# A change to a kernel

A Trainium2 kernel in Tile. Each change is traced through the code before it is run; then its result is given, and at the end why.

## The inputs

From the reference program:

~~~python
kernel_name = 'mk_gnn_preln_d1_gnn_r8_e6f850'
def setup_inputs(seed: int=0):
    np.random.seed(seed)
    _w = jnp.asarray
    def _rec_inputs():
        import jax
        import jax.numpy as jnp
        _gk = jax.random.key(seed)
        x = -0.000202 + 1 * jax.random.normal(jax.random.fold_in(_gk, 1), (12500, 128), jnp.float32)
        _s = jax.random.randint(jax.random.fold_in(_gk, 2), (200000,), 0, 12500, jnp.int32)
        _d = jax.random.randint(jax.random.fold_in(_gk, 3), (200000,), 0, 12500, jnp.int32)
        _loop = jnp.arange(12500, dtype=jnp.int32)
        src = jnp.concatenate([_s, _d, _loop])
        dst = jnp.concatenate([_d, _s, _loop])
        _o = jnp.argsort(dst, stable=True)
        src = src[_o]
        dst = dst[_o]
        edge_attr_20 = -8.62073e-06 + 0.999901 * jax.random.normal(jax.random.fold_in(_gk, 12), (412500, 20), jnp.float32)
        edge_weight = jax.random.uniform(jax.random.fold_in(_gk, 13), (412500,), jnp.float32, 0.0, 0.999999)
        return (x, src, dst, edge_attr_20, edge_weight)
    x, src, dst, edge_attr_20, edge_weight = _rec_inputs()
    def _L0_gnn_setup():
        import jax, jax.numpy as jnp
        import numpy as np
        N_ATOMS = 6250
        N_EDGES = 200000
        N_ATOM_BASIS = 128
        N_RBF = 20
        N_FILTERS = 128
        LOG2 = 0.6931471805599453
        def ssp(x):
            return jax.nn.softplus(x) - LOG2
        key = jax.random.key(seed)
        ks = jax.random.split(key, 16)
        x = jax.random.normal(ks[0], (N_ATOMS, N_ATOM_BASIS), dtype=jnp.float32)
        f_ij = jax.random.normal(ks[1], (N_EDGES, N_RBF), dtype=jnp.float32)
        rcut_ij = jax.random.uniform(ks[2], (N_EDGES,), dtype=jnp.float32)
        idx_i = jnp.sort(jax.random.randint(ks[3], (N_EDGES,), 0, N_ATOMS))
        idx_j = jax.random.randint(ks[4], (N_EDGES,), 0, N_ATOMS)
        s = lambda fi: 1.0 / np.sqrt(fi)
        W_in2f = jax.random.normal(ks[5], (N_ATOM_BASIS, N_FILTERS), dtype=jnp.float32) * s(N_ATOM_BASIS)
        W_f1 = jax.random.normal(ks[6], (N_RBF, N_FILTERS), dtype=jnp.float32) * s(N_RBF)
        b_f1 = jnp.zeros((N_FILTERS,), dtype=jnp.float32)
        W_f2 = jax.random.normal(ks[7], (N_FILTERS, N_FILTERS), dtype=jnp.float32) * s(N_FILTERS)
        b_f2 = jnp.zeros((N_FILTERS,), dtype=jnp.float32)
        W_o1 = jax.random.normal(ks[8], (N_FILTERS, N_ATOM_BASIS), dtype=jnp.float32) * s(N_FILTERS)
        b_o1 = jnp.zeros((N_ATOM_BASIS,), dtype=jnp.float32)
        W_o2 = jax.random.normal(ks[9], (N_ATOM_BASIS, N_ATOM_BASIS), dtype=jnp.float32) * s(N_ATOM_BASIS)
        b_o2 = jnp.zeros((N_ATOM_BASIS,), dtype=jnp.float32)
        return {'x': x, 'f_ij': f_ij, 'rcut_ij': rcut_ij, 'idx_i': idx_i, 'idx_j': idx_j, 'W_in2f': W_in2f, 'W_f1': W_f1, 'b_f1': b_f1, 'W_f2': W_f2, 'b_f2': b_f2, 'W_o1': W_o1, 'b_o1': b_o1, 'W_o2': W_o2, 'b_o2': b_o2}
    _L0_gnn_all = _L0_gnn_setup()
    _L0_gnn_in = {k: v for k, v in _L0_gnn_all.items() if k in ('W_in2f', 'W_f1', 'b_f1', 'W_f2', 'b_f2', 'W_o1', 'b_o1', 'W_o2', 'b_o2')}
    del _L0_gnn_all
    return {'x': x, 'src': src, 'dst': dst, 'edge_attr_20': edge_attr_20, 'edge_weight': edge_weight, 'L0_gnn_W_in2f': _L0_gnn_in['W_in2f'], 'L0_gnn_W_f1': _L0_gnn_in['W_f1'], 'L0_gnn_b_f1': _L0_gnn_in['b_f1'], 'L0_gnn_W_f2': _L0_gnn_in['W_f2'], 'L0_gnn_b_f2': _L0_gnn_in['b_f2'], 'L0_gnn_W_o1': _L0_gnn_in['W_o1'], 'L0_gnn_b_o1': _L0_gnn_in['b_o1'], 'L0_gnn_W_o2': _L0_gnn_in['W_o2'], 'L0_gnn_b_o2': _L0_gnn_in['b_o2']}
~~~

## The kernel

This version passes the check below. Parts that the changes do not touch are left out, as marked.

~~~python
import itertools
import math
from contextlib import ExitStack
import concourse.bass as bass
import concourse.tile as tile
from concourse import mybir
from concourse.ap import dram_disjoint_views
from concourse.masks import make_identity
from concourse._compat import with_exitstack
F32 = mybir.dt.float32
BF16 = mybir.dt.bfloat16
F16 = mybir.dt.float16
I32 = mybir.dt.int32
AF = mybir.ActivationFunctionType
ALU = mybir.AluOpType
PSUM = bass.MemoryType.PSUM
P = 128
TG = 16
# ... lines 19 to 25 stand in the diff
BG = 8
ZR = 8
ZN = 1
WR = 32
UT = 7
# ... lines 31 to 46 stand in the diff
    return -(-a // b)
def sequence(n_edges):
    permuted = SORTED
    n = NPG + ceil_div(n_edges - NPG * NCHUNK * WIN, NCHUNK * CH)
    off, size = [], []
    e = 0
    for g in range(n):
        for _ in range(NCHUNK):
            w = WIN if g in permuted else CH
            off.append(min(e, n_edges))
            size.append(max(0, min(w, n_edges - e)))
            e += w
    return permuted, n, off, size
@with_exitstack
def gnn_kernel(
    ctx: ExitStack,
    tc: tile.TileContext,
    x: bass.AP,
    src_t: bass.AP,
    dst_t: bass.AP,
    dst_c: bass.AP,
    rcut_t: bass.AP,
    f_t: bass.AP,
    src_n: bass.AP,
# ... lines 71 to 85 left out
):
# ... lines 87 to 90 left out
    NT = NG * TG
    NW = NPG * NCHUNK
    assert D == P and src_n.shape == (P, NT) and max(SETS) * NCHUNK <= P
    NTILE = ceil_div(N, P)
    SUMT = ceil_div(N + P, P)
    parts = next(n for n in range(3, SUMT + 1) if SUMT % n == 0)
    NCH = sum(n > 0 for n in size)
    ends_at = [sum(SEGS[:i + 1]) for i in range(len(SEGS))]
# ... lines 99 to 115 left out
    place_of = {s: k for k, s in enumerate(steps)}
    def step_of(chunk):
        return place_of[divmod(chunk, NCHUNK)]
    const = ctx.enter_context(tc.tile_pool(name="const", bufs=1))
    NBLK = NTILE
    NFLAG = 6 * len(SEGS) + 10
    QB = QT * NBLK
    DEEP = ceil_div(FIXED, NBLK)
    DEPTH = [next(d for d in (4, 2, 1) if n * NCHUNK * d <= P) for n in SETS]
    ROOM = [DEEP * NBLK if d > 1 else FIXED for d in DEPTH]
    assert DEEP == 4 and DEEP * NBLK - FIXED <= ZR
    assert sum(SEGS) == NG
    off = off + [n_edges]
    class Segment:
        def __init__(self, k):
            self.g0 = sum(SEGS[:k])
            self.c0 = self.g0 * NCHUNK
            self.c1 = min((self.g0 + SEGS[k]) * NCHUNK, NCH)
            own = [off[c] * N // n_edges for c in (self.c0, self.c1)]
            self.b0 = max(0, own[0] - P // 2) // (P * BG) * BG
            self.b1 = min(NBLK, ceil_div(own[1] + P // 2, P * BG) * BG)
            here = [g for g in permuted if self.g0 <= g < self.g0 + SEGS[k]]
            self.nw = len(here) * NCHUNK
            self.here = here
            ended = [i for i in range(len(SETS)) if permuted[sum(SETS[:i + 1]) - 1] in here]
            assert len(ended) < 2 and sum(SETS) == NPG
            self.set = ended[0] if ended else None
            self.kw = SETS[self.set] * NCHUNK if ended else 0
            self.deep = DEPTH[self.set] if ended else 1
            self.kw *= self.deep
            plain = (self.c1 - self.c0 - self.nw) * CH
            apart = 1 - (own[1] - own[0]) / (plain + self.nw * WIN)
            def mean(fixed, width=P):
                m = WIN * apart * width / N
# ... lines 150 to 153 left out
                return (plain * apart * width / N + self.nw * over) / QT
            most = mean(FIXED // NBLK)
            self.T = int(ceil_div(2 * (2 * most + 4 * (2 * most) ** 0.5), P))
            def low(m):
                return max(0, int(m - 5 * m ** 0.5)) // ZR * ZR
            self.low = low(mean(ceil_div(FIXED, NBLK)))
# ... lines 160 to 184 left out
    def sbuf(name, shape, dtype=F32):
        return const.tile(shape, dtype, name=name)
    def spread(t, n):
        return t[:, None, :].to_broadcast([t.shape[0], n, P])
    QN = QT * P
    NQ = ceil_div(N, QN)
    NC = NG * NCHUNK
    NPART = ceil_div(NC, P)
    WP = 3 * WR
    tables = [(0, QN)]
    for q in range(NQ):
        start = max(0, q * QN - NEAR)
        tables.append((start, (q + 1) * QN + NEAR + P - start))
    table_of = []
    for c in range(NC):
        n = off[c] * N // n_edges
        table_of.append(0 if n < QN - NEAR - P else min(n // QN, NQ - 1) + 1)
    ident = sbuf("ident", [P, P])
    eps = sbuf("eps", [P, 1])
    half = sbuf("half", [P, 1])
    win, wf1, wf2, wo1, wo2 = (sbuf(n, [P, P]) for n in ("win", "wf1", "wf2", "wo1", "wo2"))
    bf1, bo1 = (sbuf(n, [P, 1]) for n in ("bf1", "bo1"))
    bf2, bo2 = (sbuf(n, [P, P]) for n in ("bf2", "bo2"))
    nbo1 = sbuf("nbo1", [P, 1])
    spare = sbuf("spare", [P, 1])
    prow = sbuf("prow", [WP, 1])
    ones = sbuf("ones", [P, 1])
    flag = sbuf("flag", [1, 1], I32)
    after = sbuf("after", [P, P], F16)
    rest_of = sbuf("rest_of", [P, P], F16)
    turn = sbuf("turn", [P, NCHUNK, QT])
    places = sbuf("places", [P, P])
    exps = sbuf("exps", [P, ceil_div(NCH, 2)])
    zero = sbuf("zero", [P, ZR * RW])
# ... lines 219 to 226 stand in the diff
    h3 = tc.dram_tile([NTILE * P, 3 * P], BF16, name="h3")
    h3_t = [tc.dram_tile([r, 3 * P], BF16, name=f"h3_{i}") for i, (_, r) in enumerate(tables)]
    rel_d = tc.dram_tile([NC, CH], BF16, name="rel_d")
    sums = tc.dram_tile([SUMT * P, P], F32, name="sums")
    segs = [Segment(k) for k in range(len(SEGS))]
    sorts = [s for s in segs if s.nw]
    sels, lifts = {}, {}
    for s in sorts:
        if s.T not in sels:
            sels[s.T] = sbuf(f"sel{s.T}", [3 * WR, QT, 4], BF16)
            lifts[s.T] = sbuf(f"lift{s.T}", [P, QT])
    fix = [tc.dram_tile([n * NCHUNK * ROOM[i], RW], F32, name=f"fix{i}")
           for i, n in enumerate(SETS)]
    fix_of = [(i, w) for i, n in enumerate(SETS) for w in range(n * NCHUNK)]
    ln = ctx.enter_context(tc.tile_pool(name="ln", bufs=2))
    state = ctx.enter_context(tc.tile_pool(name="state", bufs=1))
    early_room = state.tile([P, NTILE * P], F32, name="early_room", tag="agg")
    parts_c = [(c0, min(P, NC - c0)) for c0 in range(0, NC, P)]
    dc = [early_room[:, k * CH:(k + 1) * CH].bitcast(I32) for k in range(NPART)]
    rel = early_room[:, NPART * CH:NPART * CH * 3 // 2 + CH].bitcast(BF16)
    rel = rel[:, :NPART * CH].rearrange("p (k e) -> p k e", e=CH)
    rows_at = NPART * CH * 3 // 2 + CH
    heads = [slice(0, FIRST), slice(FIRST, NC)]
    shifts = [sbuf(f"shift{i}", [1, h.stop - h.start], I32) for i, h in enumerate(heads)]
# ... lines 251 to 254 left out
    def load_x(q):
        n = min(QT, NTILE - q * QT)
        full = min(n, N // P - q * QT)
        xb = ln.tile([P, QT, P], F32, name="xb")
# ... lines 259 to 268 left out
    def bounds(i, engine):
        h = heads[i]
        c0 = h.start
        while c0 < h.stop:
            t = table_of[c0]
            c1 = next((c for c in range(c0, h.stop) if table_of[c] != t), h.stop)
            engine.memset(base[:, c0:c1], float(tables[t][0]))
            engine.memset(last_w[:, c0:c1], float(tables[t][1] - WR))
            c0 = c1
            yield
# ... lines 279 to 290 left out
    def relative(k):
        n = parts_c[k][1]
        d0 = ln.tile([P, 1], F32, name="d0")
        nc.vector.tensor_copy(d0[:n, :], dc[k][:n, 0:1])
        nc.vector.tensor_scalar(rel[:n, k, :], dc[k][:n, :], d0[:n, :], None, op0=ALU.subtract)
    def rel_store(k):
        c0, n = parts_c[k]
        nc.sync.dma_start(rel_d[c0:c0 + n, :], rel[:n, k, :])
    def ranges(psum):
        ends = ln.tile([P, 2, NPART], F32, name="ends", bufs=1)
        for i, op in enumerate((ALU.max, ALU.min)):
            for k in range(NPART):
                nc.vector.tensor_reduce(ends[:, i, k:k + 1], rel[:, k, :],
                                        axis=mybir.AxisListType.X, op=op)
                yield
        nc.vector.tensor_scalar(ends[:, 0, :], ends[:, 0, :], float(WR), None, op0=ALU.is_ge)
        nc.vector.tensor_scalar(ends[:, 1, :], ends[:, 1, :], 0.0, None, op0=ALU.is_lt)
        while quads:
            yield
        worst = ln.tile([P, 1], F32, name="worst_rel", bufs=1)
# ... lines 311 to 314 left out
    def constants():
        early[0] = load_x(0)
# ... lines 317 to 324 left out
        nc.scalar.dma_start(bf2, b_f2[None, :].to_broadcast([P, P]))
# ... lines 326 to 328 left out
        prow_i = early_room[:WP, rows_at + 5 * NC:rows_at + 5 * NC + 1].bitcast(I32)
# ... lines 330 to 341 left out
        nc.vector.memset(rel[:, NPART - 1, :], 0.0)
# ... lines 343 to 346 left out
        nc.vector.tensor_copy(prow, prow_i)
        nc.vector.scalar_tensor_tensor(after, ident, BIG, after, op0=ALU.mult, op1=ALU.add)
# ... lines 349 to 351 left out
    def permute_constants():
# ... lines 353 to 357 left out
        yield
        for q in range(3):
            rows = slice(WR * q, WR * q + RBF)
            w = ln.tile([P, P], F32, name="w_left", bufs=1)[rows, :]
# ... lines 362 to 366 left out
            yield
        nc.vector.tensor_add(every, after, rest_of)
        for t in range(QT):
            nc.vector.tensor_scalar(dump[:, t:t + 1], spare, float(sorts[0].rows - N + t * P), None,
                                    op0=ALU.add)
        at = ln.tile([P, 1], F32, name="row_at", bufs=1)
        at_i = ln.tile([P, 1], I32, name="row_at_i", bufs=1)
        nc.vector.tensor_scalar(at, spare, -float(N), None, op0=ALU.add)
        nc.vector.tensor_copy(at_i, at)
        nc.vector.tensor_scalar(at_i, at_i, WR - 1, None, op0=ALU.bitwise_and)
        nc.vector.tensor_copy(at, at_i)
        yield
        ind = ln.tile([P, 5], F32, name="ind", bufs=1)
        nc.vector.tensor_scalar(ind, places[:, RBF:RBF + 5], at, None, op0=ALU.is_equal)
        for T in sels:
            edge_t = T * P
            half_t = edge_t / 2
            for t, (e0, e1, c) in enumerate(((1.0, 0.0, -edge_t), (0.5, 0.5, -half_t - 1.0),
                                             (0.5, 0.5, -half_t), (0.0, 1.0, -1.0))):
                turn_t = -1.0 if t % 2 else 1.0
                nc.vector.memset(lifts[T][:, t:t + 1], c - BIG * turn_t + P // 2)
                nc.vector.tensor_copy(sels[T][:, t, 0:3], ind[:3 * WR, 0:3])
                w = ln.tile([P, 2], F32, name="sel_w", bufs=1)
                nc.vector.tensor_scalar(w[:, 0:1], ind[:, 2:3], float(edge_t), None, op0=ALU.mult)
                nc.vector.scalar_tensor_tensor(w[:, 0:1], ind[:, 3:4], e0 * P, w[:, 0:1],
                                               op0=ALU.mult, op1=ALU.add)
# ... lines 393 to 409 stand in the diff
        nc.sync.dma_start(bo1, b_o1[:, None])
        nc.sync.dma_start(bo2, b_o2[None, :].to_broadcast([P, P]))
    def late_biases(psum):
        nc.vector.tensor_scalar(nbo1, bo1, -1.0, None, op0=ALU.mult)
        b12 = psum.tile([P, QT, P], F32, name="b12_out", tag="acc")[:, 0, :]
        nc.tensor.matmul(b12, bo1.to_broadcast([P, P]), wo2, start=True, stop=True)
        nc.vector.tensor_add(bo2, b12, bo2)
    early = {}
    quads = []
    def make_h(q, psum, halves=False):
        n = min(QT, NTILE - q * QT)
        xb = early.pop(q, None)
        if xb is None:
            xb = load_x(q)
            for _ in range(6 if halves else 3):
                yield
        st = ln.tile([P, QT, 6], F32, name="st")
        mv = ln.tile([P, QT, 2], F32, name="mv")
        for i in range(n):
            nc.vector.bn_stats(st[:, i, :], xb[:, i, :])
            nc.vector.bn_aggr(mv[:, i, :], st[:, i, :])
        if halves:
            yield
        rs = ln.tile([P, QT], F32, name="rs")
        nc.scalar.activation(rs[:, :n], mv[:, :n, 1], AF.Ln, bias=eps)
        nc.scalar.activation(rs[:, :n], rs[:, :n], AF.Exp, scale=-0.5)
        yield
        ve = ln.tile([P, QT], F32, name="ve")
        nc.vector.tensor_scalar(ve[:, :n], mv[:, :n, 1], EPS, -0.5, op0=ALU.add, op1=ALU.mult)
        r2 = ln.tile([P, QT], F32, name="r2")
# ... lines 440 to 446 left out
        yield
        if halves:
            yield
# ... lines 450 to 452 left out
        if halves:
            yield
        xT = ln.tile([P, QT, P], F32, name="xT")
        nc.scalar.activation(xT[:, :n, :], xps[:, :n, :], AF.Relu)
        yield
# ... lines 458 to 460 left out
        if halves:
            yield
        left = ln.tile([P, QT, P], F32, name="left")
        nc.scalar.activation(left[:, :n, :], hps[:, :n, :], AF.Copy)
        hb = ln.tile([P, QT, 3, P], BF16, name="hb")
        nc.scalar.activation(hb[:, :n, 0, :], left[:, :n, :], AF.Copy)
        yield
        nc.vector.tensor_sub(left[:, :n, :], left[:, :n, :], hb[:, :n, 0, :])
        if halves:
            yield
        nc.scalar.activation(hb[:, :n, 1, :], left[:, :n, :], AF.Copy)
        yield
        nc.vector.tensor_sub(hb[:, :n, 2, :], left[:, :n, :], hb[:, :n, 1, :])
        for (b, rows), table in zip(tables, h3_t):
            lo = max(0, b - q * QN) // P
            hi = min(n, (b + rows - q * QN) // P)
            if lo < hi:
# ... lines 478 to 481 left out
                if b + rows == QN:
                    yield
# ... lines 484 to 491 left out
        yield
# ... lines 493 to 501 left out
    def x_pieces(t0, n):
# ... lines 503 to 506 left out
        if full:
            pieces.append((P, slice(0, full), slice(n0, n0 + full * P)))
        if rest:
            pieces.append((rest, slice(full, n), slice(n0 + full * P, N)))
# ... lines 511 to 514 left out
    def x_bias(xo, pieces):
        for p, cs, rows in pieces:
            xi = xo[:p, cs, :]
            nc.vector.tensor_add(xi, xi, spread(bo2[:p, :], xi.shape[1]))
    def finish(t0, n, sT, quad, psum, z, xo=None, bank=("v", 3)):
        pieces = x_pieces(t0, n)
        if xo is None:
            xo = quad.tile([P, QT, P], F32, name="xo", bufs=6)
# ... lines 523 to 526 left out
        r_n = quad.tile([P, 2, CH], F32, name="r_out", tag="r", bufs=RB)[:, 0, :n * P]
        nc.scalar.activation(r_n, z, AF.Abs, bias=bo1)
        softplus_logs(r_n)
        yield
        nc.vector.scalar_tensor_tensor(r_n, z, nbo1, r_n, op0=ALU.max, op1=ALU.add)
        yield
# ... lines 533 to 535 left out
        yield
# ... lines 537 to 539 left out
        yield
        for p, cs, rows in pieces:
            nc.sync.dma_start(out[rows, :].rearrange("(c p) f -> p c f", p=p), xo[:p, cs, :])
    def anyway(edge, quad, psum):
        before = edge.tile([P, P], F32, name="before", bufs=1)
# ... lines 545 to 552 left out
        with tc.For_i(0, NGA, 1) as g:
# ... lines 554 to 558 left out
            for name, t in (("src", src_t), ("dst", dst_t)):
                e = edge.tile([P, TG], I32, name=name)
                nc.sync.dma_start(e, t[:, bass.ds(g * TG, TG)])
                ends.append(e)
            rcut = edge.tile([P, TG], F32, name="rcut")
            nc.sync.dma_start(rcut, rcut_t[:, bass.ds(g * TG, TG)])
            src = edge.tile([P, TG], F32, name="src_f")
# ... lines 566 to 574 left out
            count = edge.tile([P, TG], F32, name="count")
            other = edge.tile([P, TG], F32, name="other")
            row = edge.tile([P, TG], I32, name="row")
            for t in range(TG):
# ... lines 579 to 581 left out
                same = quad.tile([P, P], F32, name="same")
                nc.vector.tensor_scalar(same, nodes, src[:, t:t + 1], rcut[:, t:t + 1],
                                        op0=ALU.is_equal, op1=ALU.mult)
                mark = quad.tile([P, P], F32, name="mark")
                nc.vector.scalar_tensor_tensor(mark, nodes, src[:, t:t + 1], before,
                                               op0=ALU.is_equal, op1=ALU.mult,
                                               accum_out=count[:, t:t + 1])
                one = slice(t, t + 1)
# ... lines 590 to 594 left out
                near = quad.tile([P, 3, P], BF16, name="near")
# ... lines 596 to 600 left out
                hg = quad.tile([P, P], F32, name="hg")
                nc.vector.tensor_add(hg, near[:, 1, :], near[:, 2, :])
                nc.vector.tensor_add(hg, hg, near[:, 0, :])
                m = quad.tile([P, P], F32, name="m")
                nc.vector.tensor_add(m, v, bf2)
# ... lines 606 to 608 left out
                o = quad.tile([P, P], F32, name="o")
# ... lines 610 to 613 left out
        for t0 in range(0, NTILE, QT):
            n = min(QT, NTILE - t0)
            o = quad.tile([P, QT, P], F32, name="s_out")
# ... lines 617 to 620 left out
            sT = quad.tile([P, QT, P], F32, name="sT")
            nc.scalar.activation(sT[:, :n, :], tps[:, :n, :], AF.Copy)
            z = psum.tile([P, 2, CH], F32, name="z_out", tag="z")[:, 0, :]
            for _ in finish(t0, n, sT[:, :n, :].rearrange("p c f -> p (c f)"), quad, psum, z):
                pass
    with tc.tile_pool(name="edge", bufs=2) as edge, tc.tile_pool(
        name="quad", bufs=3
    ) as quad, tc.tile_pool(name="psum", bufs=1, space=PSUM) as psum, tc.tile_pool(name="state_ps", bufs=1, space=PSUM) as state_ps:
        NB = 2
        SB = 8
        kept = {}
        NEXT = table_of.index(1) - 1
# ... lines 633 to 664 left out
        turns = itertools.count()
        def behind(put, name):
            tc.add_manual_dep(put.ins, name,
                              mybir.DependencyInfo(mybir.DependencyClass.Sync,
                                                   mybir.DependencyReason.DATA),
                              reason="order of scatters")
        def paced(put, k, i, n):
            for event, ahead in PACE.get(i, ()) if n > 1 or i else PACE.get(1, PACE.get(0, ())):
                name = behind_of.get((event, min(k + ahead, NCH - 1)))
                if name:
                    behind(put, name)
        class Group:
            by_part = False
            def __init__(self, g):
                self.g = g
                self.seg = next(s for s in segs if s.g0 * NCHUNK <= g * NCHUNK < s.c1)
                self.n = min(NCHUNK, NCH - g * NCHUNK)
                if g % NB == 0:
                    f = edge.tile([P, NB, CH], F32, name="f")
                    for j in range(NCHUNK):
                        n = min(NB, NG - g)
                        nc.sync.dma_start(f[32 * j:32 * j + RBF, :n, :],
                                          f_n[g:g + n, j].rearrange("b k n -> k b n"))
                    kept["f"] = f
                self.f = kept["f"][:, g % NB, :]
                i = g - self.seg.g0
                if i % SB == 0:
                    w = min(SB, ceil_div(self.seg.c1, NCHUNK) - g) * TG
                    cols = slice(g * TG, g * TG + w)
                    src_i = edge.tile([P, SB * TG], I32, name="src_i")
                    nc.sync.dma_start(src_i[:, :w], src_n[:, cols])
                    rcut = edge.tile([P, SB * TG], F32, name="rcut")
                    nc.sync.dma_start(rcut[:, :w], rcut_n[:, cols])
                    kept["cols"] = [w, src_i, rcut]
                self.cols = kept["cols"]
                self.at = slice(i % SB * TG, (i % SB + 1) * TG)
                if g == 0:
                    rel_store(0)
                if g not in permuted:
                    self.rel = edge.tile([WP, NCHUNK, CH], BF16, name="rel", bufs=3)
                    nc.sync.dma_start(self.rel, rel_d[g * NCHUNK:(g + 1) * NCHUNK, :][None, :, :]
                                      .to_broadcast([WP, NCHUNK, CH]))
                self.inb = {}
                self.found = 0
                self.pair = {}
                self.near = {}
                self.out = {}
            def rows(self, c):
                k = self.g * NCHUNK + c
                t = table_of[k]
                i = int(k >= FIRST)
                at = k - heads[i].start
                self.near[c] = edge.tile([WP, P], BF16, name="near", bufs=8)
                start = nc.sync.value_load(shifts[i][0:1, at:at + 1], min_val=0,
                                           max_val=tables[t][1] - WR)
                rows = h3_t[t][bass.ds(start, WR), :]
                if self.by_part:
                    for q in range(WP // WR):
                        nc.sync.dma_start(self.near[c][q * WR:(q + 1) * WR, :],
                                          rows[:, q * P:(q + 1) * P])
                else:
                    nc.sync.dma_start(self.near[c], rows.rearrange("r (k f) -> (r k) f", f=P))
            def columns(self):
                if len(self.cols) == 3:
                    w, src_i, _ = self.cols
                    part = edge.tile([P, SB * TG], I32, name="part", bufs=1)
                    nc.vector.tensor_scalar(part[:, :w], src_i[:, :w], 7, None,
                                            op0=ALU.logical_shift_right)
                    blk = edge.tile([P, SB * TG], F32, name="blk")
# ... lines 734 to 736 left out
                    place = edge.tile([P, SB * TG], F32, name="place")
                    nc.vector.tensor_copy(place[:, :w], src_i[:, :w])
                    seg = self.seg
                    row = edge.tile([P, 2, SB * TG], F32, name="row_of", bufs=1)
# ... lines 741 to 749 left out
                    start = edge.tile([P, SB * TG], F32, name="start")
# ... lines 751 to 762 left out
                self.rcut, self.blk, self.place, self.start = (t[:, self.at] for t in self.cols[2:])
            def hidden(self, c):
                z = psum.tile([P, 2, CH], F32, name="z")
                for k in range(2):
                    rows = slice(32 * (c + k), 32 * (c + k) + RBF)
# ... lines 768 to 770 left out
            def hidden_exp(self, c):
                z = self.pair[c]
                i = (self.g * NCHUNK + c) // 2
                r = quad.tile([P, 2, CH], F32, name="r", bufs=RB)
# ... lines 775 to 779 left out
            def blocks(self, c):
                inb = quad.tile([P, QT, NBLK], F16, name="inb", bufs=4)
                nc.vector.tensor_tensor(
                    inb, count_ps[:, None, :NBLK].to_broadcast([P, QT, NBLK]),
                    self.blk[:, c * QT:(c + 1) * QT, None].to_broadcast([P, QT, NBLK]),
                    op=ALU.is_equal)
                self.inb[c] = inb.rearrange("p t b -> p (t b)")
            def rank(self, c):
                seg = self.seg
                if c == 0:
                    self.top = edge.tile([P, TG], F32, name="top")
                    self.slot = edge.tile([P, TG], I32, name="slot", bufs=4)
# ... lines 792 to 794 left out
                for i, at in enumerate(seg.cleared):
                    if k != at or k == seg.c0:
                        continue
                    used = self.used()
                    if i == 0:
                        self.limit(6 * len(segs), ALU.is_gt, seg.low, used[:, :, :seg.b1])
                    else:
                        self.limit(6 * len(segs) + 1, ALU.is_gt, seg.low,
                                   used[:, :, seg.b1:NBLK - 1])
                        self.limit(6 * len(segs) + 2, ALU.is_gt, seg.low_last,
                                   used[:, :, NBLK - 1:])
                nc.tensor.matmul(free, after, self.inb[c], start=k == seg.c0, stop=False,
                                 skip_group_check=True)
                kept["inb"] = self.inb[c]
            def rank_end(self, c):
# ... lines 810 to 812 left out
                if self.g * NCHUNK + c == seg.c1 - 1:
                    self.pass_on()
                    i = 6 * segs.index(seg)
# ... lines 816 to 819 left out
                    nc.vector.tensor_add(both[:, :, 0, :], both[:, :, 0, :], both[:, :, 1, :])
                    for b0, b1 in ((0, seg.b0), (seg.b0, seg.b1), (seg.b1, NBLK)):
                        i += 1
                        if b0 < b1:
                            self.limit(i + 1, ALU.is_gt, seg.tiles(b0) * P // 2,
                                       both[:, :, 0, b0:b1])
                if c == self.n - 1 or self.g == 0 or place_of[self.g, c + 1] > place_of[self.g, c] + 1:
                    w = slice(self.found * QT, (c + 1) * QT)
                    self.found = c + 1
                    top = self.top[:, w]
                    nc.vector.scalar_tensor_tensor(top, top, BIG + (seg.T + 1) * P / 2 - 1.0,
                                                   turn.rearrange("p c t -> p (c t)")[:, w],
                                                   op0=ALU.min, op1=ALU.mult)
                    nc.vector.tensor_add(self.slot[:, w], top, self.start[:, w])
            def pass_on(self):
                nc.tensor.matmul(free, rest_of, kept["inb"], start=False, stop=False,
                                 skip_group_check=True)
            def used(self):
                used = state.tile([1, QT, NBLK], F32, name="used")
                nc.vector.tensor_copy(used.rearrange("p t b -> p (t b)"), free[0:1, :])
                return used
            def limit(self, k, op, bound, used):
                ext = state.tile([1, 1], F32, name="ext")
                nc.vector.tensor_reduce(ext, used, axis=mybir.AxisListType.XY,
# ... lines 844 to 861 stand in the diff
                return v
            def value(self, c, v):
                r = self.pair[c // 2 * 2][:, c % 2, :]
                for i in range(QT):
                    done = nc.tensor.matmul(v[:, i, :], r[:, i * P:(i + 1) * P], wf2,
                                     start=False, stop=True, skip_group_check=True)
                behind_of["value", place_of[self.g, c]] = done.ins.name
                return v
            def pick(self, c, at, ps):
                near = self.near.pop(c)
                for i in range(QT):
                    done = nc.tensor.matmul(ps[:, i, :], at[:, i * P:(i + 1) * P], near,
                                     start=i == 0, stop=i == QT - 1, skip_group_check=True)
                behind_of["pick", place_of[self.g, c]] = done.ins.name
            def picked(self, c, ps):
                hg = quad.tile([P, QT, P], F32, name="hg", bufs=2)
                for i in range(QT):
                    j = c * QT + i
                    nc.scalar.activation(hg[:, i, :], ps[:, i, :], AF.Copy,
                                         scale=self.rcut[:, j:j + 1])
                return hg
            def message(self, c, v, hg):
                if c % 2 == 0:
                    kept["o"] = quad.tile([P, 2 * QT, RW], F32, name="o", bufs=4)
# ... lines 886 to 890 left out
            def put(self, c):
                o = self.out.pop(c)
                views = self.seg.views
                for i in range(QT):
# ... lines 895 to 901 left out
                    paced(put, place_of[self.g, c], i, QT)
# ... lines 903 to 911 left out
        apart = step_of(segs[0].c1 - 1) + 1
        def quad_room():
            return quad.tile([P, QT, P], F32, name="xo", bufs=6).rearrange("p c f -> p (c f)")
        class Permuted(Group):
# ... lines 916 to 920 left out
            def rows(self, c):
                if c % 2 == 0:
                    at = quad_room().bitcast(BF16).rearrange("p (w e) -> p w e", w=2)
                    self.at_of[c // 2] = at
                    for q in range(WP // WR):
                        nc.sync.dma_start(at[q * WR:(q + 1) * WR], self.from_.ev[c // 2][WP:])
# ... lines 927 to 929 left out
            def hidden(self, c):
                z = psum.tile([P, 2, CH], F32, name="z")
                ev = self.from_.ev[c // 2]
                for k in range(2):
                    for q in range(3):
                        nc.tensor.matmul(z[:, k, :], w1s[:, q, :], ev[:3 * WR, k, :],
# ... lines 936 to 939 left out
            def blocks(self, c):
# ... lines 941 to 944 left out
                inb = quad.tile([P, QT, NBLK], F16, name="inb", bufs=4)
                nc.vector.tensor_tensor(
                    inb, count_ps[:, None, :NBLK].to_broadcast([P, QT, NBLK]),
                    blk[:, :, None].to_broadcast([P, QT, NBLK]), op=ALU.is_equal)
                self.inb = inb.rearrange("p t b -> p (t b)")
            def rank(self, c):
# ... lines 951 to 954 left out
                nc.tensor.matmul(free, after, kept["inb"], start=False, stop=False,
                                 skip_group_check=True)
            def rank_end(self, c):
# ... lines 958 to 968 left out
                if self.g == seg.here[-1] and seg is not sorts[-1]:
                    by = sorts[sorts.index(seg) + 1].rows - seg.all + by
# ... lines 971 to 975 left out
            def window(self, c):
                self.at_w = self.at_of[c // 2][:WP, c % 2, :]
            def picked(self, c, ps):
                hg = quad.tile([P, QT, P], F32, name="hg", bufs=2)
# ... lines 980 to 984 left out
            def message(self, c, v, hg):
                if c % 2 == 0:
                    kept["o"] = quad.tile([P, 2 * QT, RW], F32, name="o", bufs=4)
                    nc.vector.tensor_copy(kept["o"][:, :, P],
                                          self.from_.scalars[:, c * QT:(c + 2) * QT, 1])
                o = kept["o"][:, c % 2 * QT:(c % 2 + 1) * QT, :]
                nc.vector.tensor_mul(o[:, :, :P], v, hg)
                self.out[c] = o
            def put(self, c):
                o = self.out.pop(c)
                put = nc.gpsimd.indirect_dma_start(
                    out=self.seg.views[next(turns) % VIEWS],
                    out_offset=bass.IndirectOffsetOnAxis(ap=self.slots[:, c:c + 1], axis=0),
                    in_=o[:, 0, :],
                    in_offset=None,
                )
                paced(put, place_of[self.g, c], 0, 1)
                i, w = fix_of[self.from_.w0 + c]
                at = w * ROOM[i]
                statics.append((fix[i][at:at + FIXED, :].rearrange("(t p) f -> p t f", p=P),
                                o[:, 1:, :]))
        statics = []
        class Permute:
            def __init__(self, g):
                self.g = g
                i = permuted.index(g)
                self.w0 = i * NCHUNK
                self.seg = next(s for s in segs if g in s.here)
                self.early = place_of[g, NCHUNK - 1] + 1 < apart
                p = place_of[g, 0]
                def in_bank(a):
                    return {p + x - a for x in (-17, -16, -15, -14, -12)} | {p - 6}
                a = next(a for a in range(6) if not in_bank(a) & counted)
                counted.update(in_bank(a))
                assert self.early or p - 21 - a > NEXT + HQ * NQ - 6
                self.slabs, self.hot, self.ev, self.inb = {}, {}, {}, {}
                self.plan = plan = {}
                def put(at, phase, f, *args):
                    plan.setdefault((at, phase), []).append(lambda: f(*args))
                put(-19 - a, "ready", self.load)
                put(-18 - a, "ready", self.columns)
                for j in range(NCHUNK):
                    put(-18 + j - a, "ready", self.blocks, j)
                    put(-17 + j - a, "product", self.count, j)
                    put(-16 + j - a, "taken", self.top_of, j)
                    put(-14 + j, "ready", self.slab, j)
                put(-13 - a, "ready", self.static)
                put(-12 - a, "product", self.prefix)
                put(-11 - a, "taken", self.position)
                for c in range(NCHUNK):
                    put(-11 + c, "ready", self.prepare, c)
                    put(-9 + c // 2 * 2, "product", self.move, c)
                for c in range(0, NCHUNK, 2):
                    put(-8 + c, "moved", self.moved, c)
                put(-6, "product", self.extract)
                put(-5, "taken", self.read)
            def bank(self):
                if not self.early:
# ... lines 1043 to 1045 left out
            def load(self):
                if self.early:
# ... lines 1048 to 1051 left out
                else:
                    col = ln.tile([P, QT, P], F32, name="col", tag="left", bufs=2)
                    col = col.rearrange("p c f -> p (c f)")
                    self.inb_room = ln.tile([P, QT, 3, P], BF16, name="inb_r", tag="hb", bufs=2)
                    self.inb_room = self.inb_room.rearrange("p c k f -> p (c k f)").bitcast(F16)
                def at(a, n=TG):
                    return col[:, a:a + n]
                self.ints = at(0, 36).bitcast(I32)
                self.part, self.inside = at(36).bitcast(I32), at(52).bitcast(I32)
                self.pc = at(68, 4 * TG).rearrange("p (t i) -> p t i", i=4)
                self.rel, self.blk, self.top, self.s, self.pos, self.diff = (
                    at(132 + i * TG) for i in range(6))
                self.o = at(132 + 6 * TG, TG // 2).bitcast(F16)
                nc.sync.dma_start(self.ints, p_i[self.w0 // NCHUNK])
            def slab(self, c):
                if self.early:
                    t = edge.tile([P, UT, RW], F32, name="m", bufs=5).rearrange("p u f -> p (u f)")
                    t = t[:, :QT * P]
                else:
                    t = ln.tile([P, QT, P], F32, name="slab", tag=("xb", "xT")[c % 2], bufs=2)
# ... lines 1072 to 1075 left out
            def columns(self):
                n = float(self.seg.b1 - self.seg.b0)
                b0 = float(self.seg.b0)
                src, dst, first = self.ints[:, :TG], self.ints[:, TG:2 * TG], self.ints[:, 2 * TG:]
# ... lines 1080 to 1094 left out
                nc.vector.tensor_tensor(self.rel.rearrange("p (j c) -> p j c", c=NCHUNK),
# ... lines 1096 to 1098 left out
            def blocks(self, j):
                if j < 3:
                    inb = self.inb_room[:, j * QB:(j + 1) * QB].rearrange("p (t b) -> p t b", b=NBLK)
                else:
                    inb = quad.tile([P, QT, NBLK], F16, name="inb", bufs=4)
                nc.vector.tensor_tensor(
                    inb, count_ps[:, None, :NBLK].to_broadcast([P, NCHUNK, NBLK]),
                    self.blk[:, j * NCHUNK:(j + 1) * NCHUNK, None].to_broadcast([P, NCHUNK, NBLK]),
                    op=ALU.is_equal)
# ... lines 1108 to 1121 left out
            def prefix(self):
                self.acc = self.bank()[:, :TG]
                nc.tensor.matmul(self.acc, after, self.o, start=True, stop=False,
                                 skip_group_check=True)
                for d in range(1, QT):
                    nc.tensor.matmul(self.acc[:, d * NCHUNK:], every, self.o[:, :TG - d * NCHUNK],
                                     start=False, stop=d == QT - 1, skip_group_check=True)
# ... lines 1129 to 1136 left out
            def prepare(self, c):
# ... lines 1138 to 1146 left out
                nc.vector.tensor_tensor(slab[:, :, 3, :],
                                        places[:, None, :WR].to_broadcast([P, QT, WR]),
                                        of_c(self.rel)[:, :, None].to_broadcast([P, QT, WR]),
                                        op=ALU.is_equal)
                hot = []
                for j in range(QT):
# ... lines 1153 to 1155 left out
                    at = j * NCHUNK + c
                    nc.vector.tensor_scalar(h, slots_of, self.pos[:, at:at + 1], None,
                                            op0=ALU.is_equal)
# ... lines 1159 to 1170 left out
            def extract(self):
                self.acc = self.bank()[:, :TG * 4].rearrange("p (j i) -> p j i", i=4)
                for j in range(TG):
                    w, i = divmod(j, QT)
                    nc.tensor.matmul(self.acc[:, j, :],
                                     self.ev[w // 2][:3 * WR, w % 2, i * P:(i + 1) * P],
                                     sels[self.seg.T][:, 0 if i else w, :],
                                     start=True, stop=True)
            def read(self):
                self.scalars = edge.tile([P, TG, 4], F32, name="scalars")
# ... lines 1181 to 1183 left out
        def sorting(k, phase):
            for g, p in permutes.items():
                for f in p.plan.get((k - place_of[g, 0] + 2, phase), ()):
                    f()
        def all_moved():
            worst = ln.tile([P, 1], F32, name="worst_rel", bufs=1)
# ... lines 1190 to 1193 left out
            k = 6 * len(segs) + 3
            nc.vector.tensor_copy(bad[:, k:k + 1], nbad)
        class Collect:
            def __init__(self, seg):
# ... lines 1198 to 1201 left out
                while b < NBLK:
                    T = seg.read(b)
# ... lines 1204 to 1207 left out
                    k = ceil_div(T, UT)
                    cuts = [T * i // k for i in range(k + 1)]
                    self.units += [(b, n, t0, t1 - t0) for t0, t1 in zip(cuts, cuts[1:])]
# ... lines 1211 to 1236 left out
            def compare(self, u):
# ... lines 1238 to 1241 left out
                for p, a, e in ((P, 0, k), (self.seg.kw, k, n)):
                    if a < e:
                        nc.vector.tensor_tensor(
                            to[:p, a:e, :], count_ps[:p, None, :].to_broadcast([p, e - a, P]),
                            self.m[u][:p, a:e, P:].to_broadcast([p, e - a, P]), op=ALU.is_equal)
# ... lines 1247 to 1267 left out
            def keep(self):
                for b in self.done:
# ... lines 1270 to 1274 left out
                    if self.seg is segs[0]:
# ... lines 1276 to 1305 left out
        def window(g, c):
            g.window(c)
            ats[place_of[g.g, c]] = g.at_w
# ... lines 1309 to 1311 left out
        def ranks(j):
            if 0 <= j < NCH:
                g, c = of(j)
                g.rank(c)
                yield
                g.rank_end(c)
        tops, ps = [], {}
        def step(k, units=(), aside=()):
# ... lines 1320 to 1338 left out
            if k == place_of[permuted[-1], 0]:
# ... lines 1340 to 1386 left out
        for i, t in enumerate(fix):
            if ROOM[i] > FIXED:
                spare_rows = t[:, :].rearrange("(w s) f -> w (s f)", s=ROOM[i])[:, FIXED * RW:]
                zeros[8 + i] = [(None, (spare_rows, zero[:SETS[i] * NCHUNK, :(ROOM[i] - FIXED) * RW]))]
        collects = [Collect(seg) for seg in segs]
        AHEAD = 3
        clears = [(seg, d) for seg in segs for d in clear(seg)]
        jobs = [(segs[0], 0), *((seg, 1) for seg in segs)]
        due = [step_of(seg.cleared[i]) - 12 + 2 * (seg is not segs[0]) for seg, i in jobs]
        todo = [sum(seg is s and (d[2] == i or s is not segs[0]) for s, d in clears)
# ... lines 1397 to 1404 left out
        at = [step_of(seg.c1 - 1) + 10 for seg in segs[:-1]]
        work = [sum(seg.read(b) for b in range(NBLK)) for seg in segs[:-1]]
        end = NCH + 6
        rate = {}
        while len(rate) < len(at):
            n = len(at) - len(rate)
            j = max(range(n), key=lambda j: sum(work[j:n]) / (end - at[j]))
            for i in range(j, n):
                rate[i] = sum(work[j:n]) / (end - at[j])
            end = at[j]
        pos = 0.0
        todo = []
        for i, c in enumerate(collects[:-1]):
            for u, (_, nb, _, nt) in enumerate(c.units):
                pos = max(pos, at[i])
# ... lines 1420 to 1433 left out
        def x_ahead(homes):
            pending = []
            for q, xo in homes:
# ... lines 1437 to 1441 left out
                yield
                yield
                if len(pending) > 2:
                    x_bias(*pending.pop(0))
            for w in pending:
                yield
# ... lines 1448 to 1452 left out
        XK = place_of[permuted[-1] + 2, 0]
        assert XK < NCH - 50
        def early_homes():
            for q in range(NX):
                if q < 6:
                    yield q, quad.tile([P, QT, P], F32, name="xo", bufs=6)
                elif q < 12:
                    yield q, ln.tile([P, QT, P], F32, name="xo", tag=("xb", "xT", "left")[q // 2 - 3],
                                     bufs=2)
                else:
                    t = ln.tile([P, QT, 3, P], BF16, name="xo", tag="hb", bufs=2)
                    yield q, as_quad(t.rearrange("p c k f -> p (c k f)")[:, :2 * CH].bitcast(F32))
        def late_homes():
            t = None
            for q in range(NX, NQ):
# ... lines 1468 to 1471 left out
                elif i == 0:
                    if q < NX + 6:
                        t = edge.tile([P, NCHUNK, CH], BF16, name="xr", tag="rel", bufs=3)
# ... lines 1475 to 1478 left out
                yield q, as_quad(t[:, i * CH:(i + 1) * CH])
        def rest():
# ... lines 1481 to 1483 left out
            yield from bounds(1, nc.vector)
            shift(1)
            for k in range(1, NPART):
# ... lines 1487 to 1489 left out
                yield
                yield
                rel_store(k)
                for _ in range(4):
                    yield
            yield from ranges(psum)
            late_biases(psum)
        def side():
            others = rest()
            for i in range(1000):
# ... lines 1500 to 1506 left out
                yield
# ... lines 1508 to 1510 left out
                yield
        with tc.manual_schedule():
            constants()
            halves = ln.tile([P, P], F16, name="halves", bufs=1)
# ... lines 1515 to 1522 left out
            early[1] = load_x(1)
# ... lines 1524 to 1584 left out
            for q in range(NQ):
                n = min(QT, NTILE - q * QT)
                sT = kept["agg"][:, q * QT:q * QT + n, :].rearrange("p c f -> p (c f)")
                outs.append(finish(q * QT, n, sT, quad, psum, z[:, q % 2, :], xs[q]))
# ... lines 1589 to 1615 left out
    with tc.If(missed > 0):
        with tc.tile_pool(name="any_e", bufs=2) as edge, tc.tile_pool(
            name="any_q", bufs=2
        ) as quad, tc.tile_pool(name="any_ps", bufs=1, space=PSUM) as psum:
            anyway(edge, quad, psum)
_WEIGHTS = ["W_in2f", "W_f1", "b_f1", "W_f2", "b_f2", "W_o1", "b_o1", "W_o2", "b_o2"]
def kernel(**inputs):
# ... lines 1623 to 1629 left out
    size = TG * P
    pad = -n_edges % size
    def padded(a, spread=0):
        more = np.arange(pad, dtype=a.dtype) * spread % x.shape[0]
# ... lines 1634 to 1639 left out
    def chunks(a, mode="constant"):
        a = np.asarray(a)
        out = np.zeros((n_groups * NCHUNK, CH) + a.shape[1:], a.dtype)
        for c, (e, n) in enumerate(zip(off, length)):
# ... lines 1644 to 1646 left out
            elif mode == "spread":
# ... lines 1648 to 1657 left out
    p_f = np.zeros((len(permuted) * NCHUNK, P, QT, WR), np.float32)
    p_f[..., :n_rbf] = windows(edge_attr).transpose(0, 2, 1, 3)
    p_f[..., n_rbf] = windows(inputs["edge_weight"]).transpose(0, 2, 1)
    p_i = np.zeros((len(permuted), P, 2 * TG + NCHUNK), np.int32)
    for i, a in enumerate((windows(inputs["src"], 1 << 20), windows(inputs["dst"]))):
        a = a.reshape(len(permuted), NCHUNK, QT, P).transpose(0, 3, 2, 1)
        p_i[:, :, i * TG:(i + 1) * TG] = a.reshape(len(permuted), P, TG)
        if i:
            p_i[:, :, 2 * TG:] = a[:, :1, 0, :]
    arrays = {
# ... lines 1668 to 1673 left out
        "src_n": by_partition(chunks(inputs["src"], mode="spread").reshape(-1)),
# ... lines 1675 to 1692 left out
~~~

## The check

Each version is built for the chip and then run in the instruction-level simulator with its race detector on. The run must end, and the outputs must be finite and agree with the reference within bounds. A version can fail by a data race, a semaphore race, a deadlock, NaN or inf, wrong values, a read of memory that it has not written, or a refusal by the build. The simulator fills memory that was never written with NaN and refuses most reads of bytes that still belong to an earlier tile. Tile gives a tile its slot at its first write; tiles of one tag take their slots in the order in which the code first writes them, while other ready work may be reordered; a deadlock over slots is found when the kernel is built. The race detector takes semaphore waits and drains, with what follows from them, as order. Queue order serves between TensorE's matmuls and transposes, except in the row-tile case below; on another engine it does not order a compute instruction's write after an earlier compute instruction's read, whatever the distance. It also counts as data races, when nothing orders them, two engines on one PSUM bank and 32-partition quadrant, reads included; two matmuls from different row tiles of one tiling mode into one bank and quadrant; and two Pool instructions in which different Q7 cores both read or both write the same 16 partitions, the cores being counted from each operand's start partition. A wait on an engine's compute instruction covers its earlier compute instructions. Most reads of SBUF or PSUM bytes last written under another tensor's name are refused, padding included.

## Change 1, to the kernel above

~~~diff
--- before.py
+++ after.py
@@ -19,7 +19,7 @@
 CH = 512
 NCHUNK = TG * P // CH
 QT = CH // P
-SEGS = (64,64,37,23,14,7)
+SEGS = (63, 54, 41, 30, 8, 14)
 RW = P + 1
 PACE = {0: (("pick", 2),)}
 VIEWS = 16
@@ -31,16 +31,15 @@
 BIG = float(1 << 11)
 EPS = 1e-5
 MOST = 1e9
-BIASED = (44, 260)
 RB = 3
 FIRST = 64
 HQ = 7
 BESIDE = 2
 PV = 106
 WIN = PV * QT
-SORTED = (6, 10, 13, 16, 20, 24, 27, 30, 34, 38, 41, 44, 48, 52, 55, 58, 62, 66, 70, 73, 77, 81, 84, 88, 92, 96, 99, 103, 107, 110, 114, 118, 121, 125, 129, 132, 136, 140, 144, 147, 151, 155, 158, 162)
+SORTED = (6, 9, 11, 18, 24, 27, 30, 37, 40, 42, 46, 50, 53, 56, 59, 61, 64, 67, 69, 72, 77, 79, 82, 85, 87, 90, 92, 98, 101, 105, 108, 110, 113, 119, 121, 124, 130, 134, 141, 146, 154, 159, 162, 164, 174, 177, 182, 185)
 NPG = len(SORTED)
-SETS = (12, 32,)
+SETS = (32, 16)
 FIXED = 3 * P
 NEAR = 2 * P
 def ceil_div(a, b):
@@ -219,8 +218,6 @@
     bad = sbuf("bad", [1, NFLAG])
     w1s = sbuf("w1s", [3 * WR, 3, P], BF16)
     slots_of = sbuf("slots_of", [P, CH], F16)
-    b_rows = sbuf("b_rows", [3 * WR, P], BF16)
-    b_ones = sbuf("b_ones", [3 * WR, P], BF16)
     every = sbuf("every", [P, P], F16)
     most_over = sbuf("most_over", [P, TG])
     dump = sbuf("dump", [P, QT])
@@ -393,17 +390,6 @@
                 nc.vector.scalar_tensor_tensor(sels[T][:, t, 3:4], ind[:3 * WR, 4:5], e1 * P,
                                                w[:3 * WR, 0:1], op0=ALU.mult, op1=ALU.add)
                 yield
-        nc.vector.memset(b_rows, 0.0)
-        nc.vector.memset(b_ones, 1.0)
-        for q in range(3):
-            w = ln.tile([P, P], F32, name="w_left", bufs=1)[WR * q:WR * q + 1, :]
-            b = b_rows[WR * q:WR * q + 1, :]
-            nc.vector.tensor_copy(w, bf2[WR * q:WR * q + 1, :])
-            for i in range(q + 1):
-                if i:
-                    nc.vector.tensor_sub(w, w, b)
-                nc.vector.tensor_copy(b, w)
-        yield
     def late_loads():
         nc.sync.dma_start(wo1, w_o1)
         nc.sync.dma_start(wo2, w_o2)
@@ -844,18 +830,15 @@
                                         op=ALU.max if op == ALU.is_gt else ALU.min)
                 nc.vector.tensor_scalar(bad[:, k:k + 1], ext, float(bound), None, op0=op)
             def window(self, c):
-                if c == 0 or self.g == 0:
-                    at = self.rel[:, c:c + 1 if self.g == 0 else NCHUNK, :]
-                    nc.vector.tensor_scalar(at, at, prow[:WP, :], None, op0=ALU.is_equal)
-                self.at_w = self.rel[:, c, :]
+                at = quad.tile([WP, CH], BF16, name="at")
+                nc.vector.tensor_scalar(at, self.rel[:, c, :], prow[:WP, :], None,
+                                        op0=ALU.is_equal)
+                self.at_w = at
             def bias(self, c):
                 v = psum.tile([P, QT, P], F32, name="v", bufs=3)
                 if self.g * NCHUNK + c < 2:
                     nc.tensor.matmul(v.rearrange("p t f -> p (t f)"),
                                      ones[0:1, :].to_broadcast([1, P]), spread(bf2[0:1, :], QT),
-                                     start=True, stop=False, skip_group_check=True)
-                elif BIASED[0] <= place_of[self.g, c] < BIASED[1]:
-                    nc.tensor.matmul(v.rearrange("p t f -> p (t f)"), b_ones, spread(b_rows, QT),
                                      start=True, stop=False, skip_group_check=True)
                 else:
                     nc.scalar.activation(v, spread(bf2, QT), AF.Copy)
~~~

### Trace

1. The hunks, in order.
 - `SEGS` goes from six entries to six other entries; this moves the group-to-segment boundaries, except the one at 188.
 - `BIASED` goes; `SORTED` and `SETS` change, hence `NPG`, `NG`, `NC`, `off`, `fix`, `DEPTH`, `ROOM`.
 - The const tiles `b_rows` and `b_ones` go.
 - The block in `permute_constants` that filled them goes, with its `yield` and one use of tag `w_left`.
 - `window` writes a new quad tile `at` [96, 512] BF16 per chunk instead of overwriting `self.rel`.
 - `bias` loses its middle arm, so places 44 to 259 take the ScalarE copy into `v`.

2. Do the counts agree? `SORTED` has 48 entries, 6 up to 185. WIN = 424, so the sorted groups hold 48·4·424 = 81408 edges. The rest is 412500 − 81408 = 331092, which over 2048 is 161.7, so 162. NG = 210. SEGS sums to 63+54+41+30+8+14 = 210, which meets `assert sum(SEGS) == NG`. SETS sums to 48, and 32·4 = 128 meets `max(SETS) * NCHUNK <= P`.

3. Do two sets end in one segment? Segments begin at groups 0, 63, 117, 158, 188, 196. The 32nd entry is 110, in segment 1; the 48th is 185, in segment 3. `len(ended) < 2` holds. Group 113 belongs to set 1 although it lies in segment 1. Earlier, set 0 ended at group 44 while 48 to 62 also lay in segment 0, so `fix_of` already splits sets inside a segment.

4. Depths: 32·4·4 and 32·4·2 exceed 128, so d = 1 and ROOM = 384; 16·4·2 = 128 gives d = 2 and ROOM = 4·98 = 392. `kw` is 128 in segments 1 and 3, which suits 128 partitions. The extra 8 rows are zeroed from `zero[:64, :8 * RW]`, inside [P, ZR·RW]. The dictionary key is now `zeros[9]` rather than `zeros[8]`. Its other keys and its reader are left out; `8 + i` is written for either set, and no printed line shows a clash.

5. Does everything sized from NC still fit? NC = 840, NPART = 7 as before. `rows_at` is 7·512·3/2 + 512 = 5888, and the last printed use ends at 5888 + 4200 + 1 = 10089, below 98·128 = 12544. Capacity is 413184, 684 past the edges, so the last chunk is empty and NCH = 839. Taking a group as about four places, XK is near 748, below 789, so `assert XK < NCH - 50` holds with room.

6. Does the closer spacing of sorted groups break the pipeline? The smallest gap is now 2 groups (9 and 11, 40 and 42, 77 and 79), about 8 places. For one group with a = 0 the bank set is p−17..−14, −12, −6. The next at p+8 has −9..−6, −4, +2, which meets −6; at a = 1 it has −10..−7, −5, +2 and is free. So `next(a for a in range(6) ...)` has an answer for such a pair. The following group is at least 20 places from the first, since no two gaps of 2 are adjacent. The starting contents of `counted` and the order `steps` are left out.

7. Slots under that spacing: the slab for c is taken at −14+c and last read by `move` at −9 or −7. The next group's first slab comes at +8−14 = −6, after both moves. With two buffers on `xb` and `xT`, or five on `m` early, the slots return in time. The late `col` lives from −19−a to about −8, at most 16 places; the third one comes at least 20 places later less a difference of a, so two buffers of `left` serve. `scalars` has two buffers, read up to `message`; the third write comes about 15 places after the first group's start. The `message` place is in left-out lines. Nothing printed makes a cycle.

8. Is the late branch allowed? The first late group is about 64, p ≈ 256. NEXT is about 8 and HQ·NQ = 175, so the bound is about 177, while 256 − 21 − 5 = 230. The assertion closes this and keeps `make_h` off the shared `ln` tags.

9. `window`: `nc.vector.tensor_scalar(at, self.rel[:, c, :], prow[:WP, :], None, op0=ALU.is_equal)`. The output is 96 partitions of 512 BF16 in SBUF; `self.rel` was filled by the broadcast DMA in the constructor, `prow` by `tensor_copy(prow, prow_i)`. The scalar is [96, 1], starting at the same partition. The comparison is the old one, out of place, so the values match. All 512 columns are written before `pick` reads `at[:, i*P:(i+1)*P]`, under the same tile. `rel` is now free after the fourth window instead of the last pick, which eases its three slots.

10. Can `at` deadlock? Quad has `bufs=3`, so the window of one ordinary chunk needs the pick of the third before it to be issued already. The distance from `window` to `pick` is in left-out lines of `step`. Tile orders the slot's reuse after PE's read. Permuted chunks do not take this tag. The suspicion stays as a small risk. In space, `at` adds 3·1024 bytes and the two const tiles give back 512; the total cannot be formed.

11. `bias` in places 44 to 259: ScalarE writes `v`, then `value` issues matmuls with `start=False`. The Trainium skill's PSUM page says ScalarE writes neither set nor clear the written-bits, so the matmul adds only where a bit is already set. Does anything clear a `v` bank's bits without setting all 512 columns? The old code took this same ScalarE arm at places 2 to 43, and from 260 on. Over 9 to 43 `make_h` was running (it starts near NEXT and lasts about 175 places), and the early sort of group 6 (p ≈ 24) ran its products around places 2 to 18. After 260 the late sorts ran under that arm as well, to group 162. So each kind of neighbour named here has stood beside a seed by ScalarE; had one left bits clear in a `v` bank, the bias would have been lost there, but `b_f2` is zeros in these inputs, so the values would not have differed. The third `v` buffer at place 2 is met in the same state as before.

12. Is the ScalarE write ordered with PE? Both name the `v` tile, so Tile puts a wait between copy and matmul, and between the previous reader and the copy. Full-tile ScalarE fp32 output into PSUM is legal. `spread(bf2, QT)` reads all 128 partitions, loaded by the broadcast DMA. No use of `b_rows`, `b_ones` or `BIASED` is left in the printed lines. The removed `yield` shortens `permute_constants` by one turn; its remaining products are written before the sorts in tracked tiles.

13. Could new segment bounds produce wrong sums? `low`, `T` and `b0`/`b1` are recomputed per segment; overflows are tested by `limit` and lead to `tc.If(missed > 0)`, whose path recomputes. Four segments now sort instead of three, and `sels`, `lifts` and the chain `sorts[sorts.index(seg) + 1]` follow the list.

14. Weighing. No certain fault is found. What remains is slot pressure on `at`, unseen schedule lines under 8-place gaps, and 2.5 KiB more SBUF. The riskiest new access is the `start=False` matmul over a ScalarE seed in places 44 to 259, closed by the unchanged `nc.scalar.activation(v, spread(bf2, QT), AF.Copy)` arm that already served on both sides of that range. The forecast is a pass, with a build refusal or slot deadlock as the likeliest alternatives.

Verdict before the run: it passes the check (chance of passing: 73 in 100).

### Result

The version deadlocked.

~~~text
DeadlockException: Deadlock detected!
Tile rcut_43935 (needed by I-43936, InstDMACopy from kernel.py::683) is waiting for a slot of tag 'rcut' (without tag= or offset=, a tile's tag is its name) of pool 'edge' (bufs=2); all of that tag's slots are held by rcut_41380, rcut_43651.
If the tiles on a line above must be live at the same time, raise bufs= for their tag or give some of them another tag.
  line 1672, in kernel: with tile.TileContext(nc) as tc:
~~~

## Trying a fix

The message says that the copy into rcut_43935 finds both slots of tag rcut in pool edge held, by rcut_41380 and rcut_43651. A Group constructor writes such a tile where i % SB == 0, with i counted from its segment's start and SB = 8. Segment 2 of the new SEGS starts at group 117 and has 41 groups, so its batches start at 117, 125, 133, 141, 149 and 157, the last with one group. Segment 3 starts the next batch at 158. The numbers fit: 43651 − 41380 = 2271 is about eight times 43935 − 43651 = 284. When group 158 is constructed, picked of the 149 batch's last groups likely still lies ahead in program order. Formerly no batch had fewer than 5 groups. A repair can remove the one-group batch; perhaps `place` has the same cycle. Even batches per segment keep SEGS and bufs.

~~~diff
--- before.py
+++ after.py
@@ -675,6 +675,8 @@
                 self.f = kept["f"][:, g % NB, :]
                 i = g - self.seg.g0
-                if i % SB == 0:
-                    w = min(SB, ceil_div(self.seg.c1, NCHUNK) - g) * TG
+                groups = ceil_div(self.seg.c1, NCHUNK) - self.seg.g0
+                sb = ceil_div(groups, ceil_div(groups, SB))
+                if i % sb == 0:
+                    w = min(sb, groups - i) * TG
                     cols = slice(g * TG, g * TG + w)
                     src_i = edge.tile([P, SB * TG], I32, name="src_i")
@@ -684,5 +686,5 @@
                     kept["cols"] = [w, src_i, rcut]
                 self.cols = kept["cols"]
-                self.at = slice(i % SB * TG, (i % SB + 1) * TG)
+                self.at = slice(i % sb * TG, (i % sb + 1) * TG)
                 if g == 0:
                     rel_store(0)
~~~

The batch sizes become 8, 8, 7, 8, 8 and 7 groups, with last batches of 7, 6, 6, 6, 8 and 7, all above the earlier minimum of 5. No batch exceeds SB, so the tile shapes and the space stay, and w still ends at its segment. The risks are a left-out line that counts batches by SB and a fault beyond group 158 that the build never reached, such as one around the eight-group segment. Chance of passing: 70 in 100.

The patched version passed the check.

The pass bears out the short batch as the cause. That `place` "has the same cycle" was a guess: its late reads are in left-out lines, and no run tested it alone. The patch cures the fault for the check; the patched version was not run on a chip. The number of column loads per segment stays as it was, and no part of the change is given up; no printed line shows another place to mend.

## Why change 1 failed

The rule, from the message, is that a tag with two slots cannot hold three live tiles, so the load two batches on has to wait for the last read of the first. That a late batch comes before those reads rests on left-out lines of the schedule. Before the change the lines were protected by the entries of `SEGS`: their remainders by 8 are 0, 0, 5, 7, 6 and 7, and none of them is 1.

On a chip. The build stops while the instructions are being ordered, so no program exists and nothing reaches a chip.

The trace in hindsight. No step visited the constructor's `if i % SB == 0`. Step 2 took the new `SEGS` only as a sum, and step 13 assumed that whatever depends on the bounds is recomputed harmlessly. Step 7 checked slots only under the closer spacing of `SORTED`, so its close, that nothing printed makes a cycle, left out the printed column loads of pool `edge`. Step 10 put the slot risk on the new `at`, which the patched version leaves alone.

Dividing each entry by 8 gives remainders 7, 6, 1, 6, 0, 6. The 1, beside `rcut = edge.tile([P, SB * TG], F32, name="rcut")` in a pool of `bufs=2`, shows three loads within ten groups. `rel` with `bufs=3`, one tile per ordinary group, hints that several groups live at once; the exact lead of the constructor is in lines left out.

Step 6 named three pairs at a gap of 2; there are also 59/61, 67/69, 85/87, 90/92, 108/110, 119/121 and 162/164. Its 20-place bound survives that recount.

To carry over. When a change resizes segments whose loads are batched from each segment's start, compute every segment's last partial batch. A batch shorter than the number of groups by which the loads run ahead of the last reads, here one group, can make three tiles of a tag live at once where the pool holds two.
